# A change to a kernel

A Trainium2 kernel in Tile for eight cores. Each change is traced through the code before it is run; then its result is given, and at the end why.

## The inputs

From the reference program:

~~~python
kernel_name = 'mk_flamingo_gated_d1_seqx_r4_d47246'
~~~

The reference program's inputs, by name, type and shape, before any split over the cores:

~~~text
x: bfloat16 [4, 1024, 256]
ctx_1024: bfloat16 [4, 64, 256]
g_xattn: bfloat16 [1]
g_ffn: bfloat16 [1]
L0_xattn_Wq: bfloat16 [256, 256]
L0_xattn_Wk: bfloat16 [256, 256]
L0_xattn_Wv: bfloat16 [256, 256]
L0_xattn_gru_wih: bfloat16 [768, 256]
L0_xattn_gru_whh: bfloat16 [768, 256]
L0_xattn_gru_bih: bfloat16 [768]
L0_xattn_gru_bhh: bfloat16 [768]
L0_xattn_slot_norm_w: bfloat16 [256]
L0_xattn_input_norm_w: bfloat16 [256]
L0_ffn_gate_w: bfloat16 [16, 256]
L0_ffn_up_w: bfloat16 [16, 1024, 256]
L0_ffn_up_b: bfloat16 [16, 1024]
L0_ffn_gw: bfloat16 [16, 1024, 256]
L0_ffn_gb: bfloat16 [16, 1024]
L0_ffn_down_w: bfloat16 [16, 256, 1024]
L0_ffn_down_b: bfloat16 [16, 256]
L0_ffn_sh_gate_w: bfloat16 [512, 256]
L0_ffn_sh_up_w: bfloat16 [512, 256]
L0_ffn_sh_down_w: bfloat16 [256, 512]
~~~

## The kernel

This version passes the check below. Parts that the changes do not touch are left out, as marked.

~~~python
import math
import concourse.bass as bass
import concourse.tile as tile
from concourse import mybir
from concourse.libnrt import PhysicalAddress, get_dma_mask_from_physical, logical_to_physical_core_id
BF = mybir.dt.bfloat16
F16 = mybir.dt.float16
F32 = mybir.dt.float32
U32 = mybir.dt.uint32
ALU = mybir.AluOpType
ACT = mybir.ActivationFunctionType
AX = mybir.AxisListType
ET = mybir.EngineType
RG = [list(range(8))]
CORES = ("core_a", "core_b", "hbm")
EDGES = (-16.02, -6.0, -3.0, -1.5, -0.5, 0.0, 0.4, 0.7, 0.9, 1.1, 1.3, 1.5, 1.8, 2.2, 3.0, 5.0, 9.0, 16.02)
ROUNDS = 5
CAP = 96
def input_shard_spec():
    return {
        "x": (None, CORES, None),
        "L0_ffn_up_w": (CORES, None, None),
        "L0_ffn_up_b": (CORES, None),
        "L0_ffn_gw": (CORES, None, None),
        "L0_ffn_gb": (CORES, None),
        "L0_ffn_down_w": (CORES, None, None),
        "L0_ffn_down_b": (CORES, None),
    }
def kernel(tc, ins, outs):
    nc = tc.nc
    hd = nc.dram_tensor("hd_rows", [4096, 256], F16)
    dd = [nc.dram_tensor(f"dd_rows{e}", [4096, 256], BF) for e in range(3)]
    with tc.sbuf_pool(name="cst", bufs=1) as P, tc.sbuf_pool(name="wk", bufs=2) as W, \
            tc.psum_pool(name="ps", bufs=1) as PS:
        with tc.manual_schedule(engines={ET.PE, ET.Activation, ET.DVE, ET.Pool, ET.SP}):
            body(tc, nc, ins, outs[0], hd, dd, P, W, PS)
def body(tc, nc, ins, out, hd, dd, P, W, PS):
    V, A, G, T, S = nc.vector, nc.scalar, nc.gpsimd, nc.tensor, nc.sync
    BUFS = {"r": 2, "z": 2, "hn": 2, "m": 1, "wt": 1}
    def ps(tag, shape, dt=F32):
        return PS.tile(shape, dt, tag=tag, name=f"ps_{tag}", bufs=BUFS[tag])
    def after(d, target, why):
        tc.add_manual_dep(d.ins, target.ins.name, mybir.DependencyInfo(
            mybir.DependencyClass.Sync, mybir.DependencyReason.DATA), reason=why)
    def rowsplit(ap):
        return ap.rearrange("(c p) f -> p c f", p=128)
    ctx_sb = P.tile([128, 2, 256], BF, name="ctx_sb")
    S.dma_start(out=ctx_sb[:], in_=ins["ctx_1024"][:, :, :].rearrange("(i j) m f -> (j m) i f", i=2))
    x_sb = P.tile([128, 4, 256], BF, name="x_sb")
    for i in range(2):
        S.dma_start(out=x_sb[:, 2 * i:2 * i + 2, :], in_=ins["x"][2 * i:2 * i + 2, :, :].rearrange("b p f -> p b f"))
    wk_sb = P.tile([128, 2, 256], BF, name="wk_sb")
    A.dma_start(out=wk_sb[:], in_=rowsplit(ins["L0_xattn_Wk"][:, :]))
    wq_sb = P.tile([128, 2, 256], BF, name="wq_sb")
    A.dma_start(out=wq_sb[:], in_=rowsplit(ins["L0_xattn_Wq"][:, :]))
    wih_sb = P.tile([128, 6, 256], BF, name="wih_sb")
    whh_sb = P.tile([128, 6, 256], BF, name="whh_sb")
    wv_sb = P.tile([128, 2, 256], BF, name="wv_sb")
    rows = P.tile([4, 128], BF, name="rows")
    rowsb = P.tile([12, 128], BF, name="rowsb")
# ... lines 61 to 67 left out
    bhn_row = P.tile([1, 256], BF, name="bhn_row")
    S.dma_start(out=bhn_row[:], in_=ins["L0_xattn_gru_bhh"][512:768].rearrange("(o f) -> o f", o=1))
    g_row = P.tile([1, 2], BF, name="g_row")
    S.dma_start(out=g_row[0:1, 0:1], in_=ins["g_xattn"][:].rearrange("(o f) -> o f", o=1))
    S.dma_start(out=g_row[0:1, 1:2], in_=ins["g_ffn"][:].rearrange("(o f) -> o f", o=1))
    gate_sb = P.tile([16, 256], BF, name="gate_sb")
    S.dma_start(out=gate_sb[:], in_=ins["L0_ffn_gate_w"][:, :])
    shg_sb = P.tile([128, 4, 256], BF, name="shg_sb")
    shu_sb = P.tile([128, 4, 256], BF, name="shu_sb")
    shd_sb = P.tile([128, 2, 512], BF, name="shd_sb")
    S.dma_start(out=shg_sb[:], in_=rowsplit(ins["L0_ffn_sh_gate_w"][:, :]))
    S.dma_start(out=shu_sb[:], in_=rowsplit(ins["L0_ffn_sh_up_w"][:, :]))
    rows2 = P.tile([32, 128], BF, name="rows2")
    db_row = P.tile([128, 2, 256], BF, name="db_row")
    raww = P.tile([128, 2, 2, 8, 256], BF, name="raww", tag="big0")
    upw, gww = raww[:, 0], raww[:, 1]
    dww = P.tile([128, 2, 2, 1024], BF, name="dww", tag="big2")
    wbf = P.tile([128, 512], BF, name="wbf")
    V.memset(wbf[:], 0.0)
    ones32 = P.tile([128, 128], F32, name="ones32")
    G.memset(ones32[:], 1.0)
    id32 = P.tile([128, 128], F32, name="id32")
    G.affine_select(out=id32[:], in_=ones32[:], compare_op=ALU.is_equal, fill=0.0, base=0,
                    pattern=[[-1, 128]], channel_multiplier=1)
    mhalf = P.tile([128, 8], F32, name="mhalf")
    G.memset(mhalf[:], -0.5)
    tiny = P.tile([128, 2], F32, name="tiny")
    V.memset(tiny[:], 0.0)
    A.activation(tiny[:, 0:1], tiny[:, 1:2], ACT.Tanh)
    onesc = P.tile([128, 1], F16, name="onesc")
    V.memset(onesc[:], 1.0)
    onesf = P.tile([128, 128], F16, name="onesf")
    G.memset(onesf[:], 1.0)
    onesbf = P.tile([128, 128], BF, name="onesbf")
    V.memset(onesbf[:], 1.0)
    idbf = P.tile([128, 128], BF, name="idbf")
    V.tensor_copy(idbf[:], id32[:])
    id16 = P.tile([128, 128], F16, name="id16")
    V.tensor_copy(id16[:], id32[:])
    idh16 = P.tile([128, 128], F16, name="idh16")
    V.tensor_scalar(idh16[:], id32[:], 0.5, None, op0=ALU.mult)
    ones1 = P.tile([1, 512], BF, name="ones1")
    V.memset(ones1[:], 1.0)
    def keep_warm(n, tag="wt"):
        p = ps(tag, [128, 512])
        for _ in range(n):
            T.matmul(p[:], lhsT=wbf[:, 0:128], rhs=wbf[:], start=True, stop=True)
    keep_warm(7)
    junk = P.tile([128, 256], BF, name="junk")
    cs = P.tile([128, 2], F32, name="cs")
    for i in range(2):
        V.scalar_tensor_tensor(junk[:], ctx_sb[:, i, :], 1.0, ctx_sb[:, i, :], op0=ALU.mult, op1=ALU.mult, accum_out=cs[:, i:i + 1])
    vc = P.tile([128, 2], F32, name="vc")
    V.tensor_scalar(vc[:], cs[:], 1.0 / 256, 1e-6, op0=ALU.mult, op1=ALU.add)
    cr = P.tile([128, 2], F32, name="cr")
    G.tensor_tensor(cr[:], vc[:], mhalf[:, 0:2], op=ALU.pow)
    st6 = P.tile([128, 4, 6], F32, name="st6")
    mv = P.tile([128, 4, 2], F32, name="mv")
# ... lines 126 to 129 left out
    vx5t = P.tile([128, 4], F32, name="vx5")
    vx5 = vx5t[:]
    V.tensor_scalar(vx5, mv[:, :, 1], 1e-5, None, op0=ALU.add)
    rstdt = P.tile([128, 4], F32, name="rstd")
    rstd = rstdt[:]
    G.tensor_tensor(rstd, vx5, mhalf[:, 0:4], op=ALU.pow)
    wihT = P.tile([128, 2, 768], BF, name="wihT")
    whhT = P.tile([128, 2, 768], BF, name="whhT")
    def gruT(src, c, tag):
        p = ps(tag, [128, 6, 128], BF)
        for q in range(6):
            T.transpose(p[:, q, :], src[:, q, 128 * c:128 * (c + 1)], idbf[:])
        return p[:].rearrange("p q f -> p (q f)")
    pn = P.tile([128, 2, 256], F16, name="pn")
    for i in range(2):
        A.activation(pn[:, i, :], ctx_sb[:, i, :], ACT.Identity, scale=cr[:, i:i + 1])
    gq = P.tile([128, 2, 256], F16, name="gq")
    for c in range(2):
# ... lines 148 to 151 left out
    cols = P.tile([128, 16], F32, name="cols")
    wslot16 = P.tile([128, 2], F32, name="wslot16")
# ... lines 154 to 159 left out
    A.copy(cols[:, 0:4], pr[:])
    A.activation(wslot16[:], cols[:, 0:2], ACT.Copy, scale=0.0625)
    pnT = P.tile([128, 2, 256], F16, name="pnT")
    for c in range(2):
        A.activation(pnT[:, c, :], pp[c][:], ACT.Identity, scale=cols[:, 2 + c:3 + c])
    pwv = ps("wt", [128, 2, 256], BF)
    for c in range(2):
        for q in range(2):
            T.transpose(pwv[:, c, 128 * q:128 * (q + 1)], wv_sb[:, q, 128 * c:128 * (c + 1)], idbf[:])
    wvT = P.tile([128, 2, 256], BF, name="wvT")
    A.copy(wvT[:].rearrange("p c f -> p (c f)"), pwv[:].rearrange("p c f -> p (c f)"))
    at = P.tile([128, 2, 256], F16, name="at")
    for c in range(2):
        p = ps("z", [128, 256])
        for j in range(2):
            T.matmul(p[:], lhsT=gq[:, j, 128 * c:128 * (c + 1)], rhs=pnT[:, j, :], start=j == 0, stop=j == 1)
        A.activation(at[:, c, :], p[:], ACT.Identity, scale=wslot16[:, c:c + 1])
    s0 = P.tile([128, 4, 256], F16, name="s0")
    for b in range(4):
        V.tensor_scalar(s0[:, b, :], x_sb[:, b, :], mv[:, b, 0:1], rstd[:, b:b + 1], op0=ALU.subtract, op1=ALU.mult)
    ms0 = P.tile([128, 4], F32, name="ms0")
# ... lines 181 to 183 left out
    rs = W.tile([128, 4], F32, name="rs")
    G.tensor_tensor(rs[:], ms0[:], mhalf[:, 0:4], op=ALU.pow)
    sl0 = P.tile([128, 2, 512], F16, name="sl0")
    p0 = [ps("r", [128, 2, 256], F16) for q in range(2)]
    for b in range(2):
        for c in range(2):
            T.transpose(p0[0][:, c, 128 * b:128 * (b + 1)], s0[:, b, 128 * c:128 * (c + 1)], id16[:])
    pwih = [gruT(wih_sb, 0, "hn")]
    for b in range(2):
        for c in range(2):
            T.transpose(p0[1][:, c, 128 * b:128 * (b + 1)], s0[:, 2 + b, 128 * c:128 * (c + 1)], id16[:])
    VT = P.tile([128, 2, 256], F16, name="VT")
# ... lines 196 to 203 left out
    xT = P.tile([128, 2, 512], BF, name="xT")
    sl = sl0
    brz = P.tile([128, 4], F32, name="brz")
    tg = P.tile([128, 2], F32, name="tg")
    zh = P.tile([128, 2, 2], F16, name="zh")
    G.memset(zh[:], 0.0)
    eps4 = P.tile([1, 4], F32, name="eps4")
    G.memset(eps4[:], 1024e-6)
    ablk = P.tile([128, 2, 2, 128], F16, name="ablk")
    G.memset(ablk[:], 0.0)
    vp = P.tile([128, 2, 768], F16, name="vp")
    def zero_piece(k):
        e, i = k // 4, k % 4
        return S.dma_start(out=dd[e][1024 * i:1024 * (i + 1), :].rearrange("(p k a) f -> p k (a f)", p=128, k=4),
                           in_=wbf[:].unsqueeze(1).to_broadcast([128, 4, 512]))
    shgT = P.tile([128, 2, 512], BF, name="shgT")
    shuT = P.tile([128, 2, 512], BF, name="shuT")
    shdT = P.tile([128, 4, 256], BF, name="shdT")
    ugT = P.tile([128, 2, 2, 2, 1024], BF, name="ugT", tag="big3")
    upT, gwT = ugT[:, 0], ugT[:, 1]
    dwT = P.tile([128, 2, 8, 256], BF, name="dwT")
# ... lines 225 to 256 left out
    def values(i):
        for n0, n1 in ((0, 512), (512, 768)):
            p = ps("r" if n0 == 0 else "z", [128, 512])
            for j in range(2):
                T.matmul(p[:, 0:n1 - n0], lhsT=VT[:, j, 128 * i:128 * (i + 1)], rhs=wihT[:, j, n0:n1], start=j == 0, stop=j == 1)
            (V.tensor_copy if i == 0 else A.copy)(vp[:, i, n0:n1], p[:, 0:n1 - n0])
    gw18 = P.tile([128, 2, 18], BF, name="gw18")
    gsq = P.tile([128, 2, 16], BF, name="gsq")
    ax = P.tile([128, 4, 18], F32, name="ax")
    wsum = P.tile([128, 16], F32, name="wsum")
    nrm = P.tile([128, 16], F32, name="nrm")
    lsend = P.tile([128, 8, 10], F32, name="lsend")
    def gate_weights():
        pgt = ps("wt", [128, 2, 16], BF)
        for c in range(2):
            T.transpose(pgt[:, c, :], gate_sb[:, 128 * c:128 * (c + 1)], idbf[0:16, 0:16])
        G.memset(gw18[:, :, 16:18], 1.0 / 256)
        V.tensor_copy(gw18[:, :, 0:16], pgt[:])
        V.scalar_tensor_tensor(gsq[:], gw18[:, :, 0:16], 1.01, gw18[:, :, 0:16], op0=ALU.mult, op1=ALU.mult)
    nsq = P.tile([128, 18], F32, name="nsq")
# ... lines 277 to 290 left out
    def gate_norms():
        phalf = P.tile([128, 16], F32, name="phalf")
        G.memset(phalf[:], 0.5)
        G.tensor_tensor(nrm[:], nsq[:, 0:16], phalf[:], op=ALU.pow)
        G.tensor_copy(lsend[:, :, 8:10], nrm[:].rearrange("p (s e) -> p s e", e=2))
    def fill(name, tag="wt", eng=A.copy):
        return filler(name, tag, eng)
    sq = None
    rc = {}
    for it in range(3):
        pm = ps("m", [128, 512])
        psc = pm[:, 0:256].rearrange("p (b m) -> p b m", b=4)
        if it > 0:
# ... lines 304 to 307 left out
            ms = W.tile([128, 4], F32, name="ms")
            V.tensor_scalar(ms[:], pm[:, 256:260], 1.0 / 256, 1e-6, op0=ALU.mult, op1=ALU.add)
            rs = W.tile([128, 4], F32, name="rs")
# ... lines 311 to 314 left out
        def hid(tag, f0, c, bias):
            p = ps(tag, [128, 512])
            for j in range(2):
                T.matmul(p[:], lhsT=whhT[:, j, f0 + 128 * c:f0 + 128 * (c + 1)], rhs=sl[:, j, :], start=j == 0, stop=j == 1 and not bias)
            if bias:
                T.matmul(p[:], lhsT=bhn_row[0:1, 128 * c:128 * (c + 1)], rhs=ones1[:], start=False, stop=True)
            return p
        if it == 0:
            pwih.append(gruT(wih_sb, 1, "hn"))
            prb = ps("wt", [128, 12], BF)
            T.transpose(prb[:], rowsb[:], idbf[0:12, 0:12])
        else:
            if it == 1:
                gate_sums()
            else:
                routing_consts_a(rc, P, V, id32)
            gr = [hid("r", 0, 0, False)]
            if it == 1:
                keep_warm(2)
        sc = W.tile([128, 4, 64], F32, name="sc")
        pt = []
        for i in range(2):
            V.tensor_mul(sc[:, 2 * i:2 * i + 2], psc[:, 2 * i:2 * i + 2], rs[:, 2 * i:2 * i + 2].unsqueeze(2).to_broadcast([128, 2, 64]))
        if it == 0:
            V.tensor_copy(wihT[:, 1, :], pwih[1])
# ... lines 340 to 343 left out
        st = W.tile([128, 4], F32, name="st")
        ex = W.tile([128, 2, 128], F16, name="ex")
# ... lines 346 to 349 left out
        ev = W.tile([128, 8, 4], F32, name="ev")
# ... lines 351 to 354 left out
        stb = W.tile([128, 2], F32, name="stb")
        V.tensor_scalar(stb[:], st[:, 0:2], -10.0 * math.log(2.0), None, op0=ALU.add)
        if it == 0:
            pwhh = [gruT(whh_sb, c, "hn") for c in range(2)]
            A.copy(whhT[:, 0, :], pwhh[0])
            V.tensor_copy(whhT[:, 1, :], pwhh[1])
# ... lines 361 to 365 left out
            V.tensor_scalar(brz[:], brz[:], 0.5, None, op0=ALU.mult)
            gr = [hid("r", 0, c, False) for c in range(2)]
            gn, gz = [], []
        else:
            if it == 1:
                routing_consts_pool(rc, P, G, ones32)
                gate_norms()
            else:
                routing_consts_b(rc, P, V, id32)
            gr.append(hid("r", 0, 1, False))
            fill(("u", 0, 0) if it == 1 else ("d", 0, 1), "wt", V.tensor_copy)()
            gn = [hid("hn", 512, 0, True)]
        pu_ = ps("m", [128, 512])
        T.matmul(pu_[:, 0:4], lhsT=ones32[0:1, :], rhs=eps4[:], start=True, stop=False, skip_group_check=True)
        xe = W.tile([128, 2, 8], F32, name="xe")
        for i in range(2):
            cmb = A.activation(xe[:, i, :], ev[:, :, i], ACT.Exp, bias=stb[:, i:i + 1], scale=-1.0)
        zs = W.tile([128, 2, 8], F32, name="zs")
        zt = W.tile([128, 2], F32, name="zt")
# ... lines 385 to 389 left out
        for i in range(2):
            T.matmul(pu_[:, 2 * i:2 * i + 2], lhsT=ex[:, i, :], rhs=zh[:, i, :], start=False, stop=True, skip_group_check=True)
        ri = W.tile([128, 4], F16, name="ri")
        with nc.allow_low_precision(reason="fp16 normaliser feeds an fp16 matmul"):
            V.reciprocal(ri[:], pu_[:, 0:4])
        zi = W.tile([128, 2], F32, name="zi")
        V.reciprocal(zi[:], zt[:])
        rb = W.tile([128, 4, 64], F16, name="rb")
        V.tensor_copy(rb[:], ri[:].unsqueeze(2).to_broadcast([128, 4, 64]))
        e2 = W.tile([128, 2, 128], F16, name="e2")
        for i in range(2):
            V.tensor_scalar(e2[:, i, :], ex[:, i, :], zi[:, i:i + 1], None, op0=ALU.mult)
        gn.append(hid("hn", 512, 0 if it == 0 else 1, True))
        pR = pu_[:, 256:512].rearrange("p (i t) -> p i t", i=2)
        for i in range(2):
            T.matmul(pR[:, i, :], lhsT=rb[:, 2 * i:2 * i + 2, :].rearrange("p j m -> p (j m)"), rhs=id16[:], start=True, stop=True)
        if it == 0:
            gn.append(hid("hn", 512, 1, True))
        else:
            gz = [hid("z", 256, c, False) for c in range(2)]
        for j in range(2):
            V.tensor_mul(ablk[64 * j:64 * (j + 1), :, j, :], e2[64 * j:64 * (j + 1)], pR[64 * j:64 * (j + 1)])
        if it == 2:
            routing_consts_c(rc, P, V, id32)
        def gx(p, f0, first):
            for i in range(2):
                T.matmul(p[:, 256 * i:256 * (i + 1)], lhsT=vp[:, i, f0:f0 + 128], rhs=ablk[:, i].rearrange("p j t -> p (j t)"),
                         start=first and i == 0, stop=True, skip_group_check=True)
        loads = []
        if it == 0:
# ... lines 420 to 424 left out
            loads.append(S.dma_start(out=rows2[16:32, :], in_=ins["L0_ffn_gb"][:, :].rearrange("e (c p) -> (e c) p", p=128)))
            loads.append(S.dma_start(out=db_row[:], in_=ins["L0_ffn_down_b"][:, :].unsqueeze(0).to_broadcast([128, 2, 256])))
            loads.append(zero_piece(0))
        elif it == 1:
# ... lines 429 to 438 left out
        def act(name, p, func, bias, scale):
            t = W.tile([128, 512], F16, name=name, bufs=1)
            A.activation(t[:], p[:], func, bias=bias, scale=scale)
            return t
        for c in range(2):
            gx(gr[c], 128 * c, False)
        if it == 0:
            gz = [hid("z", 256, c, False) for c in range(2)]
        for c in range(2):
            gx(gz[c], 256 + 128 * c, False)
        tr = [act(f"tr{c}", gr[c], ACT.Tanh, brz[:, c:c + 1], 0.5) for c in range(2)]
        px_, u = [], []
# ... lines 451 to 456 left out
        for c in range(2):
            t = W.tile([128, 512], F16, name=f"u{c}", bufs=1)
            V.scalar_tensor_tensor(t[:], tr[c][:], 1.0, gn[c][:], op0=ALU.add, op1=ALU.mult)
            T.matmul(px_[c][:], lhsT=idh16[:], rhs=t[:], start=False, stop=True, skip_group_check=True)
        evs = [fill(win[0], "wt"), fill(win[1], "hn"), fill(win[2], "hn")]
        n_, zq, wq_ = [], [], []
        for c in range(2):
            tz = act(f"tz{c}", gz[c], ACT.Tanh, brz[:, 2 + c:3 + c], 0.5)
            n_.append(act(f"n{c}", px_[c], ACT.Tanh, cols[:, 8 + c:9 + c], 1.0))
            wc = W.tile([128, 512], F16, name=f"wc{c}", bufs=1)
# ... lines 467 to 469 left out
        nsl = W.tile([128, 2, 512], F16, name="sl")
# ... lines 471 to 473 left out
        sq = W.tile([128, 2, 512], F16, name="sq", bufs=1)
        if it == 2:
            xs = W.tile([128, 2, 512], F16, name="xs", bufs=1)
        zcs = [W.tile([128, 512], F16, name=f"zc{c}", bufs=1) for c in range(2)]
# ... lines 478 to 499 left out
        if it == 1:
            mx2 = P.tile([128, 4], F32, name="mx2")
            V.tensor_scalar(mx2[:], mv[:, :, 0], 2.0, None, op0=ALU.mult)
            tgc = P.tile([128, 3], F32, name="tgc")
# ... lines 504 to 520 left out
    v1 = P.tile([128, 4], F32, name="v1")
    V.scalar_tensor_tensor(v1[:], pq[:, :, 16], tg[:, 0:1], mx2[:], op0=ALU.mult, op1=ALU.add)
    v3 = P.tile([128, 4], F32, name="v3")
    V.scalar_tensor_tensor(v3[:], pss[:, 0, :], tgc[:, 2:3], vx5, op0=ALU.mult, op1=ALU.add)
    v2 = P.tile([128, 4], F32, name="v2")
    V.scalar_tensor_tensor(v2[:], v1[:], tgc[:, 0:1], pq[:, :, 16], op0=ALU.mult, op1=ALU.mult)
    v4 = P.tile([128, 4], F32, name="v4")
    V.scalar_tensor_tensor(v4[:], pss[:, 1, :], tgc[:, 1:2], v3[:], op0=ALU.mult, op1=ALU.add)
    v5 = P.tile([128, 4], F32, name="v5")
    V.tensor_add(v5[:], v4[:], v2[:])
    v6 = P.tile([128, 4], F32, name="v6")
    G.tensor_scalar(v6[:], v5[:], 1e-5, None, op0=ALU.max)
    r1 = P.tile([128, 4], F32, name="r1")
    G.tensor_tensor(r1[:], v6[:], mhalf[:, 0:4], op=ALU.pow)
    rl = P.tile([128, 4, 17], F32, name="rl")
    V.scalar_tensor_tensor(rl[:], pq[:, :, 0:17], tg[:, 0:1], ax[:, :, 0:17], op0=ALU.mult, op1=ALU.add)
    mw = P.tile([128, 4, 16], F32, name="mw")
    V.tensor_mul(mw[:], rl[:, :, 16:17].to_broadcast([128, 4, 16]), wsum[:].unsqueeze(1).to_broadcast([128, 4, 16]))
    V.tensor_sub(mw[:], rl[:, :, 0:16], mw[:])
    x1 = P.tile([128, 4, 256], F32, name="x1")
    def x1_rows(b):
        V.scalar_tensor_tensor(x1[:, b, :], pf[b // 2][:, b % 2, :], tg[:, 0:1], x_sb[:, b, :], op0=ALU.mult, op1=ALU.add)
    x1_rows(0)
    V.tensor_mul(lsend[:, :, 0:8].rearrange("p s (b e) -> p s b e", e=2),
                 mw[:].rearrange("p b (s e) -> p s b e", e=2),
                 r1[:].unsqueeze(1).unsqueeze(3).to_broadcast([128, 8, 4, 2]))
    L = P.tile([128, 8, 10], F32, name="L")
    with tc.collective(replica_groups=RG, shared_outs=[L[:]], sems=1) as cc:
        (sem,) = cc.sems
        inc = cc.remote_dma_broadcast_einops(L[:], lsend[:], remote_sem=sem, rearrange="R p S f -> S p R f")
        cc.wait_inc(sem, inc, acquire=[L[:]])
    nm1 = P.tile([128, 4], F32, name="nm1")
    V.scalar_tensor_tensor(nm1[:], rl[:, :, 16], -1.0, r1[:], op0=ALU.mult, op1=ALU.mult)
    h16 = P.tile([128, 4, 256], F16, name="h16")
    for b in range(1, 4):
        x1_rows(b)
    for b in range(4):
        if b < 2:
            A.activation(h16[:, b, :], x1[:, b, :], ACT.Identity, bias=nm1[:, b:b + 1], scale=r1[:, b:b + 1])
        else:
            G.tensor_scalar(h16[:, b, :], x1[:, b, :], r1[:, b:b + 1], nm1[:, b:b + 1], op0=ALU.mult, op1=ALU.add)
    plr = [ps("z", [128, 2, 128]) for _ in range(2)]
    lx = P.tile([128, 4, 8, 2, 8], F32, name="lx")
    for b in range(4):
        (V.tensor_copy if b % 2 == 0 else A.copy)(lx[:, b], L[:, :, 2 * b:2 * b + 2].unsqueeze(3).to_broadcast([128, 8, 2, 8]))
        T.transpose(plr[b // 2][:, b % 2, :], lx[:, b].rearrange("p r e j -> p (r e j)"), id32[:])
    keep_warm(6)
    lrt = P.tile([128, 512], F32, name="lrt")
    lr = lrt[:]
    A.copy(lrt[:, 0:256], plr[0][:].rearrange("p b t -> p (b t)"))
    pidx, it512, it32, scst, ustr, c17, crow, one32, _ = rc["pool"]
    jm2, em32, jm4 = rc["a"]
    j1, j0 = rc["b"]
    edw, k17, emat, esel = rc["c"]
    nj = P.tile([128, 2], F32, name="nj")
    nP = P.tile([128, 1], F32, name="nP")
    V.scalar_tensor_tensor(nj[:], em32[:], 1.0, L[:, 0, 8:10], op0=ALU.mult, op1=ALU.mult, accum_out=nP[:])
    t2 = W.tile([128, 2], F32, name="t2")
    V.tensor_scalar(t2[:], j0[:], nP[:, 0:1], None, op0=ALU.mult)
    edn = P.tile([128, 2, 17], F32, name="edn")
    V.tensor_scalar(edn[:], edw[:], nP[:, 0:1], None, op0=ALU.mult)
    V.tensor_copy(lrt[:, 256:512], plr[1][:].rearrange("p b t -> p (b t)"))
    scr = P.tile([128, 512], F16, name="scr")
    scrA = P.tile([128, 512], BF, name="scrA")
    hT16 = P.tile([128, 2, 512], F16, name="hT16")
    acs = P.tile([128, 4, 512], BF, name="acs")
    pend = []
    with tc.collective(replica_groups=RG, shared_outs=[hd[:, :]], sems=1) as cc:
        (sem,) = cc.sems
        inc = cc.remote_dma_broadcast_einops(hd[:, :].rearrange("(R b p) f -> p R b f", R=8, b=4), h16[:], remote_sem=sem, repeat="R p b f -> S p R b f")
        cc.wait_inc(sem, inc, acquire=[hd[:, :]])
    def hT_mm():
        pT = ps("hn", [128, 2, 512], F16)
        for c in range(2):
            for b in range(4):
                T.transpose(pT[:, c, 128 * b:128 * (b + 1)], h16[:, b, 128 * c:128 * (c + 1)], id16[:])
        def rest():
            A.copy(hT16[:].rearrange("p c f -> p (c f)"), pT[:].rearrange("p c f -> p (c f)"))
        return rest
    def shared_mm(f):
        pgg, pu = ps("z", [128, 512]), ps("hn", [128, 512])
        for j in range(2):
            T.matmul(pgg[:], lhsT=shgT[:, j, 128 * f:128 * (f + 1)], rhs=hT16[:, j, :], start=j == 0, stop=j == 1)
        for j in range(2):
            T.matmul(pu[:], lhsT=shuT[:, j, 128 * f:128 * (f + 1)], rhs=hT16[:, j, :], start=j == 0, stop=j == 1)
        def rest():
            sg_ = W.tile([128, 512], F16, name="silu")
            A.activation(sg_[:], pgg[:], ACT.Silu)
            if f == 3:
                V.tensor_mul(acs[:, f, :], pu[:], sg_[:])
                return
            su_ = W.tile([128, 512], F16, name="shup")
            A.copy(su_[:], pu[:])
            G.tensor_mul(acs[:, f, :], su_[:], sg_[:])
        return rest
    els = P.tile([128, 4], F32, name="els")
    Lv = L[:, :, 0:8].rearrange("p r (b e) -> p e r b", e=2)
    vals = P.tile([128, 2, 65], F16, name="vals")
    nvals = P.tile([128, 2, 65], F16, name="nvals")
    cnt = [P.tile([128, 2], F32, name=f"cnt{r % 2}") if r < 2 else None for r in range(2)]
    stp = P.tile([128, ROUNDS, 2], F32, name="stp")
    jt2 = P.tile([128, ROUNDS, 2], F32, name="jt2")
    lo0 = P.tile([128, 2], F32, name="lo0")
    wd0 = P.tile([128, 1], F32, name="wd0")
    junk2 = P.tile([128, 2, 17], F32, name="junk2")
    lo = None
    for r in range(ROUNDS):
        ct = cnt[r % 2]
        A.activation(scrA[:], lr, ACT.Sign, bias=t2[:, 1:2], accum_out=ct[:, 1:2])
        V.tensor_scalar(scr[:], lr, t2[:, 0:1], None, op0=ALU.is_ge, op1=ALU.add, accum_out=ct[:, 0:1])
        for rest in pend:
            rest()
        pend = []
        if r == ROUNDS - 1:
            nl = W.tile([128, 1], F32, name="nlast")
            V.scalar_tensor_tensor(nl[:], stp[:, r - 1, 0:1], kk[:, 0:1], lo[:, 0:1], op0=ALU.mult, op1=ALU.add)
            V.tensor_scalar(els[:, 2:4], esel[:], nl[:, 0:1], None, op0=ALU.mult)
            pls = ps("hn", [128, 4])
            T.matmul(pls[:], lhsT=ones32[:], rhs=els[:], start=True, stop=True)
            pc = ps("m", [128, 2, 16])
            for e in range(2):
                T.matmul(pc[:, e, :], lhsT=ones1[0:1, 0:128], rhs=crow[:], start=e == 0, stop=False, skip_group_check=True)
            c32 = W.tile([128, 2, 2, 8], F16, name="c32")
            V.tensor_mul(c32[:], jm4[:], ct[:].unsqueeze(1).unsqueeze(3).to_broadcast([128, 2, 2, 8]))
            T.matmul(pc[:].rearrange("p e q -> p (e q)"), lhsT=onesf[:], rhs=c32[:].rearrange("p e k j -> p (e k j)"),
                     start=False, stop=True, skip_group_check=True)
            evf = fill(("g", 1, 1), "wt")
            elb = P.tile([128, 4], F32, name="elb")
            V.tensor_copy(elb[:], pls[:])
            k32 = W.tile([128, 2, 16], F32, name="k32")
            kk2 = W.tile([128, 2], F32, name="kk2")
            for e in range(2):
                V.tensor_scalar(k32[:, e], pc[:, e], 511.5, None, op0=ALU.is_ge, op1=ALU.add, accum_out=kk2[:, e:e + 1])
            thr2 = P.tile([128, 2], F32, name="thr2")
            V.tensor_mul(thr2[:], kk2[:], elb[:, 0:2])
            V.tensor_add(thr2[:], thr2[:], elb[:, 2:4])
            break
        pc = ps("m", [128, 16])
        T.matmul(pc[:], lhsT=ones1[0:1, 0:128], rhs=crow[:], start=True, stop=False)
        c16 = W.tile([128, 16], F16, name="c16")
        V.tensor_mul(c16[:].rearrange("p (k j) -> p k j", k=2), jm2[:], ct[:].unsqueeze(2).to_broadcast([128, 2, 8]))
        T.matmul(pc[:], lhsT=emat[:].rearrange("p r e j -> p (r e j)"), rhs=c16[:], start=False, stop=True)
        if r == 0:
            pend.append(hT_mm())
        elif r < 4:
            pend.append(shared_mm(r - 1))
        if r != 2:
            keep_warm(2)
        if r == 1:
            G.tensor_scalar(stp[:, :, 0], c17[:], wd0[:, 0:1], None, op0=ALU.mult)
            G.tensor_scalar(stp[:, :, 1], stp[:, :, 0], -1.0, None, op0=ALU.mult)
            G.tensor_scalar(jt2[:, :, 0], stp[:, :, 0], j1[:, 0:1], None, op0=ALU.mult)
            G.tensor_scalar(jt2[:, :, 1], stp[:, :, 1], j1[:, 3:4], None, op0=ALU.mult)
            G.tensor_scalar(els[:, 0:2], esel[:], stp[:, ROUNDS - 1, 0:1], None, op0=ALU.mult)
        elif r > 1:
            nl = W.tile([128, 2], F32, name="nl")
            V.scalar_tensor_tensor(nl[:], stp[:, r - 1, :], kk[:, 0:1], lo[:], op0=ALU.mult, op1=ALU.add)
            lo = nl
        if 0 < r < ROUNDS - 1:
            l2 = W.tile([128, 2], F32, name="l2")
            V.tensor_add(l2[:], lo[:], jt2[:, r + 1, :])
        if r == 0:
            V.tensor_scalar(k17[:, 0:16], pc[:], 511.5, None, op0=ALU.is_ge)
            for k, acc in ((0, lo0[:, 0:1]), (1, wd0[:])):
                V.scalar_tensor_tensor(junk2[:, k, :], k17[:], 1.0, edn[:, k, :], op0=ALU.mult, op1=ALU.mult, accum_out=acc)
            V.tensor_scalar(lo0[:, 1:2], lo0[:, 0:1], -1.0, None, op0=ALU.mult)
            lo = lo0
            t2 = W.tile([128, 2], F32, name="t2")
            V.scalar_tensor_tensor(t2[:], j1[:, 1:3], wd0[:, 0:1], lo0[:], op0=ALU.mult, op1=ALU.add)
            continue
        k16 = W.tile([128, 16], F32, name="k16")
        kk = W.tile([128, 1], F32, name="kk")
        V.tensor_scalar(k16[:], pc[:], 511.5, None, op0=ALU.is_ge, op1=ALU.add, accum_out=kk[:])
        if r < ROUNDS - 1:
            t2 = W.tile([128, 2], F32, name="t2")
            V.scalar_tensor_tensor(t2[:], stp[:, r, :], kk[:, 0:1], l2[:], op0=ALU.mult, op1=ALU.add)
        if r == ROUNDS - 2:
            V.tensor_copy(vals[:, :, 32:64].rearrange("p e (r b) -> p e r b", r=8), Lv)
            V.tensor_copy(vals[:, :, 64], pidx[:].to_broadcast([128, 2]))
    evf()
    msk = P.tile([128, 2, 32], F16, name="msk")
    V.tensor_tensor(msk[:].rearrange("p e (r b) -> p e r b", r=8), Lv, thr2[:].unsqueeze(2).unsqueeze(3).to_broadcast([128, 2, 8, 4]), op=ALU.is_ge)
    pos = P.tile([128, 2, 32], F16, name="pos")
    pb = []
    V.tensor_tensor_scan(pos[:].rearrange("p e t -> p (e t)"), one32[:], msk[:].rearrange("p e t -> p (e t)"), 0.0, op0=ALU.mult, op1=ALU.add)
    for e in range(2):
        p = ps("m" if e == 0 else "hn", [128, 2])
        for k in range(2):
            T.matmul(p[:, k:k + 1], lhsT=ustr[:, k, :], rhs=pos[:, e, 31:32], start=True, stop=True)
        pb.append(p)
    idx, scor, xg = [], [], []
    pvs = []
    for e in range(2):
        gb_ = W.tile([128, 512], F16, name="geb")
        ge_ = W.tile([128, 512], F16, name="gee")
        V.tensor_scalar(vals[:, e, 0:32], pos[:, e, :], pb[e][:, 0:1], None, op0=ALU.add)
        V.tensor_scalar(gb_[:], it512[:], pb[e][:, 0:1], None, op0=ALU.is_ge)
        A.activation(nvals[:, e, :], vals[:, e, :], ACT.Copy, scale=-1.0)
        V.tensor_scalar(ge_[:], it512[:], pb[e][:, 1:2], None, op0=ALU.is_ge)
        if e == 0:
            evf = fill(("d", 1, 0), "hn")
        pv = ps("r" if e == 0 else "z", [128, 4, 65])
        for s in range(4):
            T.matmul(pv[:, s, :], lhsT=gb_[:, 128 * s:128 * (s + 1)], rhs=vals[:, e, :], start=True, stop=False)
            T.matmul(pv[:, s, :], lhsT=ge_[:, 128 * s:128 * (s + 1)], rhs=nvals[:, e, :], start=False, stop=True)
        if e == 1:
            keep_warm(3, "hn")
        cm = W.tile([128, 4, 32], F32, name="cm")
        V.tensor_tensor(cm[:], pv[:, :, 0:32], scst[:].unsqueeze(2).to_broadcast([128, 4, 32]), op=ALU.is_le)
        tt = P.tile([128, 4], F32, name=f"tt{e}")
        V.tensor_reduce(tt[:], cm[:], axis=AX.X, op=ALU.add)
        ix = P.tile([128, 4], U32, name=f"ix{e}")
        V.scalar_tensor_tensor(ix[:], tt[:], 128.0, pv[:, :, 64], op0=ALU.mult, op1=ALU.add)
        idx.append(ix)
        pvs.append((pv, tt))
        g = P.tile([128, 4, 256], F16, name=f"xg{e}")
        for s in range(4):
            G.indirect_dma_start(out=g[:, s, :], out_offset=None, in_=hd[:, :],
                                 in_offset=bass.IndirectOffsetOnAxis(ap=ix[:, s:s + 1], axis=0))
        xg.append(g)
        if e == 1:
            posv = pos[:, 1, :].rearrange("p (r b) -> p r b", r=8)
            e8 = P.tile([128, 8], F16, name="e8")
            V.memset(e8[:], 0.0)
            V.tensor_copy(e8[:, 1:8], posv[:, 0:7, 3])
            d8 = P.tile([128, 8], F16, name="d8")
            V.tensor_sub(d8[:], posv[:, :, 3], e8[:])
            pb8 = ps("hn", [128, 16])
            T.matmul(pb8[:, 0:8], lhsT=ustr[:, 0, :], rhs=d8[:], start=True, stop=True)
            T.matmul(pb8[:, 8:16], lhsT=onesf[:], rhs=d8[:], start=True, stop=True)
        evf()
        if e == 0:
            evf = shared_mm(3)
    evf = fill(("d", 1, 1), "wt")
    pr2 = ps("m", [128, 32], BF)
    T.transpose(pr2[:], rows2[:], idbf[0:32, 0:32])
    cols2 = P.tile([128, 32], F32, name="cols2")
    A.copy(cols2[:], pr2[:])
    cb32 = rc["cb"]
    cqs = []
    csend = P.tile([128, 8, 2], F32, name="csend")
    def one_hot(e):
        cq = P.tile([128, 4, 32], F32, name=f"cq{e}")
        V.tensor_tensor(cq[:], it32[:].unsqueeze(1).to_broadcast([128, 4, 32]), pvs[e][1][:].unsqueeze(2).to_broadcast([128, 4, 32]), op=ALU.is_equal)
        cqs.append(cq)
    def scores(e):
        cw = W.tile([128, 4, 32], F32, name="cw")
        V.tensor_mul(cw[:], cqs[e][:], pvs[e][0][:, :, 32:64])
        sl_ = P.tile([128, 4], F32, name=f"sl_{e}")
        V.tensor_reduce(sl_[:], cw[:], axis=AX.X, op=ALU.add)
        sc_ = P.tile([128, 4], F32, name=f"sc_{e}")
        A.activation(sc_[:], sl_[:], ACT.Tanh, scale=0.5)
        scor.append(sc_)
    b8 = P.tile([128, 8], F32, name="b8")
    V.scalar_tensor_tensor(b8[:], pb8[:, 0:8], -1.0, e8[:], op0=ALU.add, op1=ALU.subtract)
    rk16 = P.tile([128, 2, 32], F16, name="rk16")
    V.tensor_add(rk16[:, 0, :].rearrange("p (r b) -> p r b", r=8), posv, b8[:].unsqueeze(2).to_broadcast([128, 8, 4]))
    V.tensor_scalar(rk16[:, 1, :], rk16[:, 0, :], -1.0, None, op0=ALU.mult)
    prk = ps("r", [128, 4, 32])
    for q in range(4):
        T.matmul(prk[:, q, :], lhsT=gb_[:, 128 * q:128 * (q + 1)], rhs=rk16[:, 0, :], start=True, stop=False)
        T.matmul(prk[:, q, :], lhsT=ge_[:, 128 * q:128 * (q + 1)], rhs=rk16[:, 1, :], start=False, stop=True)
    mx8 = P.tile([128, 1], F32, name="mx8")
    V.tensor_reduce(mx8[:], pb8[:, 8:16], axis=AX.X, op=ALU.max)
    V.tensor_scalar(csend[:, :, 1], mx8[:].to_broadcast([128, 8]), CAP + 0.5, None, op0=ALU.is_ge)
    rk = P.tile([128, 4], F32, name="rk")
    tok1 = P.tile([128, 4, 32], F32, name="tok1")
    ixf = P.tile([128, 4], F32, name="ixf")
    def ranks():
        cw = W.tile([128, 4, 32], F32, name="cw")
        V.tensor_mul(cw[:], cqs[1][:], prk[:])
        V.tensor_reduce(rk[:], cw[:], axis=AX.X, op=ALU.add)
    def tokens():
        V.tensor_tensor(tok1[:], cb32[:].rearrange("p r b -> p (r b)").unsqueeze(1).to_broadcast([128, 4, 32]),
                        pvs[1][0][:, :, 64:65].to_broadcast([128, 4, 32]), op=ALU.add)
        V.scalar_tensor_tensor(ixf[:], pvs[1][1][:], 128.0, pvs[1][0][:, :, 64], op0=ALU.mult, op1=ALU.add)
    own8 = P.tile([128, 4, 8], F16, name="own8")
    rowc = P.tile([128, 4], U32, name="rowc")
    orank = P.tile([128, 4, 128], F16, name="orank")
    crv = P.tile([128, 8, 2], F32, name="crv")
    late = P.tile([128, 8, 768], BF, name="late", tag="big2")
    oh, p1t = late[:, :, 0:512], late[:, :, 512:768]
    flag = []
    def slot_codes_a():
        G.tensor_mul(tok1[:], tok1[:], cqs[1][:])
        with nc.allow_low_precision(reason="integers up to 512"):
            V.tensor_reduce(own8[:], tok1[:].rearrange("p s (r b) -> p s r b", r=8), axis=AX.X, op=ALU.add)
        for q in range(4):
            G.tensor_scalar(orank[:, q, :], it512[:, 0:128], rk[:, q:q + 1], None, op0=ALU.is_equal)
    def slot_codes_b():
        pcd = ps("m", [128, 8])
        for q in range(4):
            T.matmul(pcd[:], lhsT=orank[:, q, :], rhs=own8[:, q, :], start=q == 0, stop=q == 3)
        codes = V.tensor_scalar(csend[:, :, 0], pcd[:], -1.0, None, op0=ALU.add)
        cd = P.tile([128, 4], F32, name="cd")
        V.tensor_reduce(cd[:], own8[:], axis=AX.X, op=ALU.add)
        V.scalar_tensor_tensor(ixf[:], ixf[:], 1.0, cd[:], op0=ALU.add, op1=ALU.subtract)
        V.tensor_add(rowc[:], ixf[:], rk[:])
        for k in range(8, 12):
            after(zero_piece(k), codes, "when the queues are idle")
        with tc.collective(replica_groups=RG, shared_outs=[crv[:]], sems=1) as cc:
            (sem,) = cc.sems
            inc = cc.remote_dma_broadcast_einops(crv[:], csend[:], remote_sem=sem, rearrange="R p S f -> S p R f")
            cc.wait_inc(sem, inc, acquire=[crv[:]])
        fm = P.tile([128, 4], F32, name="fm")
        G.tensor_tensor(fm[:], crv[:, 0:4, 1], crv[:, 4:8, 1], op=ALU.add)
        G.tensor_tensor(fm[:, 0:2], fm[:, 0:2], fm[:, 2:4], op=ALU.add)
        fi = P.tile([128, 1], U32, name="fi")
        G.tensor_tensor(fm[:, 0:1], fm[:, 0:1], fm[:, 1:2], op=ALU.add)
        G.tensor_scalar(fi[:], fm[:, 0:1], 0.5, None, op0=ALU.is_ge)
        flag.append(nc.values_load(fi[0:1, 0:1], engines=[ET.Pool], min_val=0, max_val=1,
                                   skip_runtime_bounds_check_because="it is the result of a comparison"))
    acb = P.tile([128, 2, 8, 512], BF, name="acb", tag="big1")
    xgT = [P.tile([128, 2, 512], F16, name=f"xgT{e}") for e in range(2)]
    def gathered(e, h, tag):
        px = ps(tag, [128, 2, 256], F16)
        for s in range(2):
            for c in range(2):
                T.transpose(px[:, c, 128 * s:128 * (s + 1)], xg[e][:, 2 * h + s, 128 * c:128 * (c + 1)], id16[:])
        A.copy(xgT[e][:, :, 256 * h:256 * (h + 1)], px[:])
    def chunk(e, f, t0=0, n=512, tags=("r", "z")):
        pu, pgg = ps(tags[0], [128, 512]), ps(tags[1], [128, 512])
        for j in range(2):
            T.matmul(pgg[:, 0:n], lhsT=gwT[:, e, j, 128 * f:128 * (f + 1)], rhs=xgT[e][:, j, t0:t0 + n], start=j == 0, stop=j == 1)
        for j in range(2):
            T.matmul(pu[:, 0:n], lhsT=upT[:, e, j, 128 * f:128 * (f + 1)], rhs=xgT[e][:, j, t0:t0 + n], start=j == 0, stop=j == 1)
        sg_ = W.tile([128, 512], F16, name="silu")
        A.activation(sg_[:, 0:n], pgg[:, 0:n], ACT.Silu, bias=cols2[:, 16 + 8 * e + f:17 + 8 * e + f])
        V.scalar_tensor_tensor(acb[:, e, f, t0:t0 + n], pu[:, 0:n], cols2[:, 8 * e + f:8 * e + f + 1], sg_[:, 0:n], op0=ALU.add, op1=ALU.mult)
    sep = P.tile([128, 8], F32, name="sep")
    def down(e):
        scat = []
        for s in range(4):
            p = ps("hn", [128, 256])
            dbs = W.tile([128, 256], F16, name="dbs")
            V.tensor_scalar(dbs[:], db_row[:, e, :], scor[e][:, s:s + 1], None, op0=ALU.mult)
# ... lines 857 to 867 left out
    def fence(scat):
        w = G.memset(sep[:, 4:5], 0.0)
        for d in scat:
            after(w, d, "all rows are in place before they are sent")
    ysb = [P.tile([128, 4, 256], BF, name=f"ysb{e}") for e in range(2)]
    p0t = P.tile([128, 8, 4, 256], BF, name="part0", tag="big0")
    p2t = P.tile([128, 8, 4, 256], BF, name="part2", tag="big3")
    one_hot(0)
    gathered(0, 0, "m")
    keep_warm(2, "hn")
    scores(0)
    evf()
# ... lines 880 to 883 left out
    for h in range(2):
        for f in range(8):
            chunk(0, f, 256 * h, 256, ("r", "z") if f % 2 == 0 else ("hn", "wt"))
            if h == 0 and f == 3:
                gathered(0, 1, "m")
# ... lines 889 to 896 left out
    def token_one_hots(x):
        V.tensor_scalar(oh[:, x, :], it512[:], crv[:, x, 0:1], None, op0=ALU.is_equal)
    for f in range(2):
        chunk(1, f)
        token_one_hots(f)
    fence(down(0))
    fin = P.tile([128, 4, 256], BF, name="fin")
# ... lines 904 to 914 left out
    def more_rows(cc, sem):
        ov = P.tile([128, 4], F32, name="ov")
        G.tensor_scalar(ov[:], rk[:], CAP - 0.5, None, op0=ALU.is_ge)
        G.tensor_mul(ysb[1][:], ysb[1][:], ov[:].unsqueeze(2).to_broadcast([128, 4, 256]))
        for q in range(4):
            G.indirect_dma_start(out=dd[2][:, :], out_offset=bass.IndirectOffsetOnAxis(ap=idx[1][:, q:q + 1], axis=0),
# ... lines 921 to 929 left out
    for b in range(4):
        for f in range(4):
            T.matmul(sums[b][:], lhsT=acs[:, f, 128 * b:128 * (b + 1)], rhs=shdT[:, f, :], start=f == 0, stop=False)
    for b in range(4):
        V.tensor_add(p0t[:, 0:4, b, :], p0t[:, 0:4, b, :], p0t[:, 4:8, b, :])
        for r in range(4):
            T.matmul(sums[b][:], lhsT=idbf[:], rhs=p0t[:, r, b, :], start=False, stop=False)
    keep_warm(3)
    got = P.tile([128, 8, 1], F32, name="got")
    with tc.collective(replica_groups=RG, shared_outs=[p1t, p2t[:], acb[:], got[:]], sems=7) as cc:
# ... lines 940 to 948 left out
        def combine(b):
            for r in range(8):
                T.matmul(sums[b][:], lhsT=oh[0:CAP, r, 128 * b:128 * (b + 1)], rhs=p1t[0:CAP, r, :], start=False, stop=r == 7)
            return V.scalar_tensor_tensor(fin[:, b, :], sums[b][:], tg[:, 1:2], x1[:, b, :], op0=ALU.mult, op1=ALU.add)
        for b in range(4):
# ... lines 954 to 966 left out
def routing_consts_pool(rc, P, G, ones32):
    pidx = P.tile([128, 1], F32, name="pidx")
    G.iota(pidx[:], pattern=[[0, 1]], base=0, channel_multiplier=1, allow_small_or_imprecise_dtypes=True)
    it512 = P.tile([128, 512], F16, name="it512")
    G.iota(it512[:], pattern=[[1, 512]], base=0, channel_multiplier=0, allow_small_or_imprecise_dtypes=True)
    it32 = P.tile([128, 32], F32, name="it32")
    G.iota(it32[:], pattern=[[1, 32]], base=0, channel_multiplier=0, allow_small_or_imprecise_dtypes=True)
    scst = P.tile([128, 4], F32, name="scst")
    G.iota(scst[:], pattern=[[128, 4]], base=0, channel_multiplier=1, allow_small_or_imprecise_dtypes=True)
    ustr = P.tile([128, 2, 128], F16, name="ustr")
    for k, op in ((0, ALU.is_gt), (1, ALU.is_ge)):
        G.affine_select(out=ustr[:, k, :], in_=ones32[:], compare_op=op, fill=0.0, base=0, pattern=[[1, 128]], channel_multiplier=-1)
    c17 = P.tile([128, ROUNDS], F32, name="c17")
    for r in range(ROUNDS):
        G.memset(c17[:, r:r + 1], 17.0 ** -r)
    crow = P.tile([1, 16], BF, name="crow")
    G.memset(crow[0:1, 0:8], 0.0)
    G.memset(crow[0:1, 8:16], 2048.0)
    one32 = P.tile([128, 64], F16, name="one32")
    G.memset(one32[:], 1.0)
    G.memset(one32[:, 32:33], 0.0)
    edt = P.tile([128, 18], F32, name="edt")
    for k, v in enumerate(EDGES):
        G.memset(edt[:, k:k + 1], v)
    cb32 = P.tile([128, 8, 4], F32, name="cb32")
    G.iota(cb32[:], pattern=[[0, 8], [128, 4]], base=1, channel_multiplier=0, allow_small_or_imprecise_dtypes=True)
    rc["cb"] = cb32
    rc["pool"] = pidx, it512, it32, scst, ustr, c17, crow, one32, edt
def routing_consts_a(rc, P, V, id32):
    jm2 = P.tile([128, 2, 8], F32, name="jm2")
    jm32, jmh = jm2[:, 0], jm2[:, 1]
    V.tensor_reduce(jm32, id32[:].rearrange("p (q j) -> p j q", j=8), axis=AX.X, op=ALU.add)
    V.tensor_scalar(jmh, jm32, 0.5, None, op0=ALU.mult)
    em32 = P.tile([128, 2], F32, name="em32")
    V.tensor_reduce(em32[:], id32[:].rearrange("p (r e j) -> p e r j", e=2, j=8), axis=AX.XY, op=ALU.add)
    jm4 = P.tile([128, 2, 2, 8], F32, name="jm4")
    for e in range(2):
        V.tensor_scalar(jm4[:, e], jm2[:], em32[:, e:e + 1], None, op0=ALU.mult)
    rc["a"] = jm2, em32, jm4
def routing_consts_b(rc, P, V, id32):
# ... lines 1007 to 1010 left out
    j1 = P.tile([128, 4], F32, name="j1")
    jt = P.tile([128, 3, 8], F32, name="jt")
# ... lines 1013 to 1015 left out
    jr = P.tile([128, 3], F32, name="jr")
# ... lines 1017 to 1021 left out
    j0 = P.tile([128, 2], F32, name="j0")
# ... lines 1023 to 1025 left out
def routing_consts_c(rc, P, V, id32):
    em32 = rc["a"][1]
    edt = rc["pool"][8]
    edw = P.tile([128, 2, 17], F32, name="edw")
# ... lines 1030 to 1033 left out
    k17 = P.tile([128, 17], F32, name="k17")
    V.memset(k17[:, 16:17], 1.0)
    emat = P.tile([128, 8, 2, 8], F16, name="emat")
    V.tensor_copy(emat[:], em32[:].unsqueeze(1).unsqueeze(3).to_broadcast([128, 8, 2, 8]))
    esel = P.tile([128, 2], F32, name="esel")
    V.tensor_copy(esel[:, 0:1], id32[:, 0:1])
    V.tensor_copy(esel[:, 1:2], id32[:, 8:9])
    rc["c"] = edw, k17, emat, esel
~~~

## The check

Each version is built for the chip and then run in the instruction-level simulator with its race detector on. The run must end, and the outputs must be finite and agree with the reference within bounds. A version can fail by a data race, a semaphore race, a deadlock, NaN or inf, wrong values, a read of memory that it has not written, or a refusal by the build. The simulator fills memory that was never written with NaN and refuses most reads of bytes that still belong to an earlier tile. Tile gives a tile its slot at its first write; tiles of one tag take their slots in the order in which the code first writes them, while other ready work may be reordered; a deadlock over slots is found when the kernel is built.

## Change 1, to the kernel above

~~~diff
--- before.py
+++ after.py
@@ -616,7 +616,6 @@
     els = P.tile([128, 4], F32, name="els")
     Lv = L[:, :, 0:8].rearrange("p r (b e) -> p e r b", e=2)
     vals = P.tile([128, 2, 65], F16, name="vals")
-    nvals = P.tile([128, 2, 65], F16, name="nvals")
     cnt = [P.tile([128, 2], F32, name=f"cnt{r % 2}") if r < 2 else None for r in range(2)]
     stp = P.tile([128, ROUNDS, 2], F32, name="stp")
     jt2 = P.tile([128, ROUNDS, 2], F32, name="jt2")
@@ -632,19 +631,19 @@
             rest()
         pend = []
         if r == ROUNDS - 1:
-            nl = W.tile([128, 1], F32, name="nlast")
-            V.scalar_tensor_tensor(nl[:], stp[:, r - 1, 0:1], kk[:, 0:1], lo[:, 0:1], op0=ALU.mult, op1=ALU.add)
-            V.tensor_scalar(els[:, 2:4], esel[:], nl[:, 0:1], None, op0=ALU.mult)
-            pls = ps("hn", [128, 4])
-            T.matmul(pls[:], lhsT=ones32[:], rhs=els[:], start=True, stop=True)
+            V.tensor_scalar(els[:, 2:4], esel[:], nlast[:, 0:1], None, op0=ALU.mult)
             pc = ps("m", [128, 2, 16])
             for e in range(2):
                 T.matmul(pc[:, e, :], lhsT=ones1[0:1, 0:128], rhs=crow[:], start=e == 0, stop=False, skip_group_check=True)
+            pls = ps("r", [128, 4])
+            T.matmul(pls[:], lhsT=ones32[:], rhs=els[:], start=True, stop=True)
             c32 = W.tile([128, 2, 2, 8], F16, name="c32")
             V.tensor_mul(c32[:], jm4[:], ct[:].unsqueeze(1).unsqueeze(3).to_broadcast([128, 2, 2, 8]))
             T.matmul(pc[:].rearrange("p e q -> p (e q)"), lhsT=onesf[:], rhs=c32[:].rearrange("p e k j -> p (e k j)"),
                      start=False, stop=True, skip_group_check=True)
             evf = fill(("g", 1, 1), "wt")
+            V.tensor_copy(vals[:, :, 32:64].rearrange("p e (r b) -> p e r b", r=8), Lv)
+            V.tensor_copy(vals[:, :, 64], pidx[:].to_broadcast([128, 2]))
             elb = P.tile([128, 4], F32, name="elb")
             V.tensor_copy(elb[:], pls[:])
             k32 = W.tile([128, 2, 16], F32, name="k32")
@@ -664,7 +663,7 @@
             pend.append(hT_mm())
         elif r < 4:
             pend.append(shared_mm(r - 1))
-        if r != 2:
+        if r not in (1, 2):
             keep_warm(2)
         if r == 1:
             G.tensor_scalar(stp[:, :, 0], c17[:], wd0[:, 0:1], None, op0=ALU.mult)
@@ -695,8 +694,8 @@
             t2 = W.tile([128, 2], F32, name="t2")
             V.scalar_tensor_tensor(t2[:], stp[:, r, :], kk[:, 0:1], l2[:], op0=ALU.mult, op1=ALU.add)
         if r == ROUNDS - 2:
-            V.tensor_copy(vals[:, :, 32:64].rearrange("p e (r b) -> p e r b", r=8), Lv)
-            V.tensor_copy(vals[:, :, 64], pidx[:].to_broadcast([128, 2]))
+            nlast = P.tile([128, 1], F32, name="nlast")
+            V.scalar_tensor_tensor(nlast[:], stp[:, r, 0:1], kk[:, 0:1], lo[:, 0:1], op0=ALU.mult, op1=ALU.add)
     evf()
     msk = P.tile([128, 2, 32], F16, name="msk")
     V.tensor_tensor(msk[:].rearrange("p e (r b) -> p e r b", r=8), Lv, thr2[:].unsqueeze(2).unsqueeze(3).to_broadcast([128, 2, 8, 4]), op=ALU.is_ge)
@@ -715,14 +714,13 @@
         ge_ = W.tile([128, 512], F16, name="gee")
         V.tensor_scalar(vals[:, e, 0:32], pos[:, e, :], pb[e][:, 0:1], None, op0=ALU.add)
         V.tensor_scalar(gb_[:], it512[:], pb[e][:, 0:1], None, op0=ALU.is_ge)
-        A.activation(nvals[:, e, :], vals[:, e, :], ACT.Copy, scale=-1.0)
-        V.tensor_scalar(ge_[:], it512[:], pb[e][:, 1:2], None, op0=ALU.is_ge)
+        V.tensor_scalar(ge_[:], it512[:], pb[e][:, 1:2], -1.0, op0=ALU.is_ge, op1=ALU.mult)
         if e == 0:
             evf = fill(("d", 1, 0), "hn")
         pv = ps("r" if e == 0 else "z", [128, 4, 65])
         for s in range(4):
             T.matmul(pv[:, s, :], lhsT=gb_[:, 128 * s:128 * (s + 1)], rhs=vals[:, e, :], start=True, stop=False)
-            T.matmul(pv[:, s, :], lhsT=ge_[:, 128 * s:128 * (s + 1)], rhs=nvals[:, e, :], start=False, stop=True)
+            T.matmul(pv[:, s, :], lhsT=ge_[:, 128 * s:128 * (s + 1)], rhs=vals[:, e, :], start=False, stop=True)
         if e == 1:
             keep_warm(3, "hn")
         cm = W.tile([128, 4, 32], F32, name="cm")
@@ -773,13 +771,12 @@
         scor.append(sc_)
     b8 = P.tile([128, 8], F32, name="b8")
     V.scalar_tensor_tensor(b8[:], pb8[:, 0:8], -1.0, e8[:], op0=ALU.add, op1=ALU.subtract)
-    rk16 = P.tile([128, 2, 32], F16, name="rk16")
-    V.tensor_add(rk16[:, 0, :].rearrange("p (r b) -> p r b", r=8), posv, b8[:].unsqueeze(2).to_broadcast([128, 8, 4]))
-    V.tensor_scalar(rk16[:, 1, :], rk16[:, 0, :], -1.0, None, op0=ALU.mult)
+    rk16 = P.tile([128, 32], F16, name="rk16")
+    V.tensor_add(rk16[:].rearrange("p (r b) -> p r b", r=8), posv, b8[:].unsqueeze(2).to_broadcast([128, 8, 4]))
     prk = ps("r", [128, 4, 32])
     for q in range(4):
-        T.matmul(prk[:, q, :], lhsT=gb_[:, 128 * q:128 * (q + 1)], rhs=rk16[:, 0, :], start=True, stop=False)
-        T.matmul(prk[:, q, :], lhsT=ge_[:, 128 * q:128 * (q + 1)], rhs=rk16[:, 1, :], start=False, stop=True)
+        T.matmul(prk[:, q, :], lhsT=gb_[:, 128 * q:128 * (q + 1)], rhs=rk16[:], start=True, stop=False)
+        T.matmul(prk[:, q, :], lhsT=ge_[:, 128 * q:128 * (q + 1)], rhs=rk16[:], start=False, stop=True)
     mx8 = P.tile([128, 1], F32, name="mx8")
     V.tensor_reduce(mx8[:], pb8[:, 8:16], axis=AX.X, op=ALU.max)
     V.tensor_scalar(csend[:, :, 1], mx8[:].to_broadcast([128, 8]), CAP + 0.5, None, op0=ALU.is_ge)
~~~

### Trace

1. The diff, hunk by hunk.
(a) `nvals` ([128,2,65] F16, pool `P`) is dropped.
(b) In round 4 `nlast` is no longer computed there; `pls` moves from tag "hn" to tag "r" and behind the two `crow` matmuls into `pc` (tag "m"). The two copies into `vals[:, :, 32:65]` arrive after `evf = fill(("g", 1, 1), "wt")`.
(c) `keep_warm(2)` is also skipped at r = 1 (tag "wt").
(d) At r = 3 the `vals` copies leave and `nlast`, [128,1] F32 from `P`, is computed.
(e) `ge_` gains a second scalar, -1.0 with `op1=ALU.mult`; both `pv` matmuls read `vals`.
(f) `rk16` shrinks from [128,2,32] to [128,32]; both `prk` matmuls read it.

2. Does `nlast` hold the same number? `ROUNDS` is 5. Formerly round 4 computed `stp[:, 3, 0:1]*kk + lo[:, 0:1]`. Now round 3 computes `stp[:, r, 0:1]` with r = 3. The `kk` it reads is the tile made in that same round, filled by `accum_out=kk[:]` a few lines earlier; round 4 breaks without making another. `lo` in round 3 became `nl` under `elif r > 1`, from `stp[:, 2, :]` and the round 2 `kk`, and round 4 does not touch it. The operands are identical.

3. Is every trip well defined? Round 0 sets `lo = lo0` and leaves at `continue`. Round 1 writes all of `stp` on GpSimd from `c17` and `wd0`, makes `l2`, then `kk`. Round 2 makes `nl`, `l2`, a new `kk`. Round 3 makes `nl`, `l2`, `kk`, then `t2` (since 3 < 4), and then `nlast` since r == ROUNDS - 2. Round 4 uses the Python name `nlast`, bound one trip earlier. The same-engine read of `kk` after its accumulator write needs a wait; the tiles are tracked, so the dependency is emitted as for `t2`, which reads the same `kk`.

4. Does `W` rotation take a tile from under `nlast`? `kk` and `nl` each have two buffers. Rounds 1, 2, 3 write `kk`, the third taking the first's slot, whose last reader is the round 2 `nl`. Nothing allocates those tags after round 3. `nlast` itself lies in `P` and is allocated once, 4 bytes, while `nvals` frees 260.

5. Who writes `els` before `pls`? `els[:, 0:2]` comes from GpSimd in round 1, `els[:, 2:4]` from the round 4 `V.tensor_scalar` that reads `nlast`. All four columns are written before `T.matmul(pls[:], lhsT=ones32[:], rhs=els[:]...)`. Output [128,4], K = 128, F32 on both sides, as formerly.

6. Can `pls` disturb the open group in `pc`? The order on the PE is now: `pc[:, 0]` with start, `pc[:, 1]` without, `pls` with start, then the `c32` matmul without start. By the Trainium skill's PSUM page a start clears the written-bits of its own 2 KiB bank only. `pls` has tag "r" and `pc` tag "m", which are separate live tiles and so separate banks. The bits set by the two `crow` matmuls stay set and the `c32` matmul adds. That suspicion closes on the bank boundary.

7. Could "r" run out of slots? `BUFS["r"]` is 2. The printed users before the loop are the GRU tiles `gr`; `pf`, `pq` and `pss` are allocated in left-out lines, but their printed readers (`rl`, `v1` to `v4`, `x1_rows(0..3)`) all stand before the loop. From round 4 on: `pls` takes a slot, freed after `V.tensor_copy(elb[:], pls[:])`. Then `pv` for e = 0 takes a slot and stays live until `scores(0)`. Then `prk` takes the other, which needs only that `elb` has been read. `elb` feeds `thr2`, which feeds `msk`, `pos` and `gb_`, so it is long done. Next come the `chunk` tiles, waiting on `scores(0)` and on the `prk` reader exactly as they did. `ranks()` is called in a left-out line, and its place is not altered.

8. Does a cycle form in manual order? Vector's order in round 4: `scr`, the pending rest, `els`, `c32`, the two `vals` copies, `elb`, `k32`. PE's: `crow` twice, `pls`, `c32` matmul, then the fill (its body is left out). `pls` waits for `els`, which waits for `nlast`, all earlier on Vector. The `c32` matmul waits for `c32`, also ahead of `elb`. `elb` waits for `pls`. No wait points backwards. The `crow` matmuls need the round 3 `pc`, released by the round 3 `k16` on Vector, earlier still.

9. Does "hn" still rotate? Removing `pls` leaves `shared_mm(2)`'s `pu`, read by its rest at the head of round 4; then `pb[1]`; then `fill(("d", 1, 0), "hn")`, evacuated by `evf()` at the end of e = 0; then `shared_mm(3)`'s `pu`; then the e = 1 `keep_warm(3, "hn")` in the slot of `pb[1]`, whose last reader `ge_` precedes it; then `pb8`, following those warming matmuls. At most two are live.

10. Skipped warm-up at r = 1: the tile it wrote is read by nobody, so only timing and "wt" occupancy change. At r = 0, 3 it still runs.

11. Is `vals` complete before its first reader? Columns 32 to 63 from `Lv` and column 64 from `pidx` are written in round 4; columns 0 to 31 per e just before the matmuls. The first read of `vals[:, e, :]` is the `gb_` matmul, later in the code. The removed ScalarE copy was the other reader. The shapes [128,2,8,4] against `Lv`'s p e r b and [128,2] against the broadcast are unchanged.

12. Is the new `ge_` legal and equal? Input `it512` F16 in SBUF, scalar one a PSUM [128,1] fp32 pointer, scalar two an immediate. The Trainium skill's VectorE page says the shared-dtype rule concerns two [P,1] operands; an immediate is fp32. Only one tensor input exists and it is in SBUF. Result is -1 or -0, exact in F16. Then (-1)·v equals the former 1·(-v) for every product, and -0 times a finite value adds zero. `pv` still subtracts the second step from the first.

13. Does every other reader of `ge_` account for the sign? The printed other reader is `prk`, after the loop, with the e = 1 tiles. Formerly `rk16[:, 1, :]` was -1 times `rk16[:, 0, :]`; now the minus sits in `ge_` and `rhs=rk16[:]` is plain. The two changes match, so no double negation or lost sign appears. `rk16[:]` is [128,32], matching `prk[:, q, :]`, all 32 columns written by the `V.tensor_add`. `nvals` has no remaining printed reader.

14. Weighing: no fault was reached. The riskiest new access is `pls` in "r" amid the open `pc` group; the separate bank closes it, and `elb`'s read frees the slot before `prk`. The sign shift is applied at both uses. The forecast is that the check is passed, with a small remainder for left-out lines.

Verdict before the run: it passes the check (chance of passing: 94 in 100).

### Result

The version passed the check.

## Why change 1 passed

A near version read memory that it had not written, or went out of bounds:

~~~text
concourse.bass_interp.WorkerFailure: Worker process crashed during simulation: 1 (exit code 1), 4 (exit code 1), 7 (exit code 1)
Worker 1 raised ValueError: Out of bounds access - some indices were bigger than the bounds check: 4095. The first is 4202 as a uint32, in I-1848.
(The other workers' errors are in this exception's `raised`, and on stderr.)
~~~

From that version to this one:

~~~diff
--- before.py
+++ after.py
@@ -772,11 +772,10 @@
     b8 = P.tile([128, 8], F32, name="b8")
     V.scalar_tensor_tensor(b8[:], pb8[:, 0:8], -1.0, e8[:], op0=ALU.add, op1=ALU.subtract)
-    rk16 = P.tile([128, 2, 32], F16, name="rk16")
-    V.tensor_add(rk16[:, 0, :].rearrange("p (r b) -> p r b", r=8), posv, b8[:].unsqueeze(2).to_broadcast([128, 8, 4]))
-    V.tensor_scalar(rk16[:, 1, :], rk16[:, 0, :], -1.0, None, op0=ALU.mult)
+    rk16 = P.tile([128, 32], F16, name="rk16")
+    V.tensor_add(rk16[:].rearrange("p (r b) -> p r b", r=8), posv, b8[:].unsqueeze(2).to_broadcast([128, 8, 4]))
     prk = ps("r", [128, 4, 32])
     for q in range(4):
-        T.matmul(prk[:, q, :], lhsT=gb_[:, 128 * q:128 * (q + 1)], rhs=rk16[:, 0, :], start=True, stop=False)
-        T.matmul(prk[:, q, :], lhsT=ge_[:, 128 * q:128 * (q + 1)], rhs=rk16[:, 1, :], start=False, stop=True)
+        T.matmul(prk[:, q, :], lhsT=gb_[:, 128 * q:128 * (q + 1)], rhs=rk16[:], start=True, stop=False)
+        T.matmul(prk[:, q, :], lhsT=ge_[:, 128 * q:128 * (q + 1)], rhs=rk16[:], start=False, stop=True)
     mx8 = P.tile([128, 1], F32, name="mx8")
     V.tensor_reduce(mx8[:], pb8[:, 8:16], axis=AX.X, op=ALU.max)
~~~

The easiest place to break was the shared operand `ge_`. The new `V.tensor_scalar(ge_[:], it512[:], pb[e][:, 1:2], -1.0, op0=ALU.is_ge, op1=ALU.mult)` puts the minus sign in the mask, and two products read that mask: `pv`, and later `prk` with the e = 1 tiles. Each must be the `gb_` product minus the step product. For `pv` the second right-hand side becomes `vals`. For `prk` the line that keeps it right is `rhs=rk16[:]` beside `ge_`, with the one plain [128,32] `rk16`.

The near version differs only there. It kept `rk16[:, 1, :]`, which is -1 times `rk16[:, 0, :]`, against the already negated `ge_`. The two signs cancel and `prk` becomes a sum of the two products. `ranks()` reduces that into `rk`, and `V.tensor_add(rowc[:], ixf[:], rk[:])` makes row indices from it. The message gives 4202 against a bound of 4095, the last row of a 4096-row tensor. The instruction I-1848 is likely an indirect transfer that uses `rowc`; its user is not printed. The gather index `ix` comes from `pv`, which is right in both versions.

The deciding rule comes from the code: a sign moved into a shared operand must be taken out of every factor that is multiplied with that operand.

On a chip. No chip run of this version is shown, and a pass in the simulator leaves that open.

The trace in hindsight. Step 13 decided it: it followed `ge_` to its second reader and matched the sign there, with step 12 giving the values -1 and -0.

Step 7 is false in "The printed users before the loop are the GRU tiles `gr`": `p0 = [ps("r", [128, 2, 256], F16) for q in range(2)]` and `values`, through `ps("r" if n0 == 0 else "z", [128, 512])`, take "r" as well. They are earlier users, so the order from round 4 on stands.

Step 8 is false in placing "the pending rest" in Vector's order of round 4: that rest is `shared_mm(2)`'s, whose printed lines are `A.activation`, `A.copy` and `G.tensor_mul`, since only f == 3 uses `V.tensor_mul`. It therefore adds nothing to Vector's order, and the other entries stand.

The pass settles the doubts of steps 6 to 9 on banks, slots and order for the simulator. Step 7 rested partly on left-out lines, for `pf`, `pq`, `pss` and the call of `ranks()`; step 8 left the fill's body open.

To carry over. When a minus sign is folded into a mask tile that several matmuls share, list every reader of that tile, later ones outside the loop included, and check that each drops its own negated operand.
